# A change to a kernel

A Trainium2 kernel in raw Bass. Each change is traced through the code before it is run; then its result is given, and at the end why.

## The inputs

From the reference program:

~~~python
kernel_name = 'mk_seq_preln_d1_jaxref_r4_1ec1fd'
~~~

The reference program's inputs, by name, type and shape:

~~~text
L0_attn_u: float32 [2, 4096, 256]
L0_attn_W_in: float32 [4640, 256]
L0_attn_conv_w: float32 [4352, 4]
L0_attn_conv_b: float32 [4352]
L0_attn_z_bias: float32 [256]
L0_attn_D: float32 [32]
L0_attn_W_out: float32 [256, 256]
L0_ffn_weight: float32 [256, 256]
L0_ffn_bias: float32 [256]
L0_ffn_delta_w: float32 [256, 8]
L0_ffn_delta_act: float32 [1]
~~~

## The kernel

This version passes the check below. Parts that the changes do not touch are left out, as marked.

~~~python
from contextlib import ExitStack
import concourse.bass as bass
from concourse import mybir
ALU = mybir.AluOpType
ACT = mybir.ActivationFunctionType
F32, F16, BF16, I32 = mybir.dt.float32, mybir.dt.float16, mybir.dt.bfloat16, mybir.dt.int32
AX = mybir.AxisListType
P = 128
D = 256
KT = D // P
NH = 32
HD = D // NH
NS = 64
T = 512
Q = 64
NC = T // Q
NSUB = T // P
NP = NH // 2
HALO = 4
HT = T // 2
# ... lines 21 to 33 left out
W_X, W_Z = NP, NP + 1
# ... lines 35 to 37 left out
class Steps:
    def __init__(self, sem, names, lead=0):
        self.sem, self.names, self.lead = sem, names.split(), lead
    def after(self, name, turn):
        return (turn + self.lead) * len(self.names) + self.names.index(name) + 1
    def turns(self, n):
        return (n + self.lead) * len(self.names)
class Dmas:
    def __init__(self, sem):
        self.sem = sem
    def done(self, n):
        return n * 16 + 16
def build(nc, u, w_in, conv_w, conv_b, z_bias, d_skip, w_out, f_w, f_b, f_dw, f_da, constf, constb, out):
    NB, L, _ = u.shape
    BPB = L // T
    NBLK = NB * BPB
# ... lines 54 to 56 left out
    with ExitStack() as ctx:
        def sb(name, shape, dt=F32):
            return ctx.enter_context(nc.sbuf_tensor(name, shape, dt))
        def sem(name):
            return ctx.enter_context(nc.semaphore(name))
        cs_d = nc.dram_tensor("cs_d", [NBLK, NH, 3, T], BF16).ap()
        ecs_d = nc.dram_tensor("ecs_d", [NBLK, NH, T], F32).ap()
        yd_d = nc.dram_tensor("yd_d", [NBLK, D, T], F32).ap()
        yo_d = nc.dram_tensor("yo_d", [NBLK, NP, P, P], F32).ap()
        CF = sb("CF", [P, constf.shape[1]])
# ... lines 67 to 69 left out
        MK4 = sb("MK4", [P, NP, NSUB])
# ... lines 71 to 73 left out
        WALL = sb("WALL", [P, NP + 2, 2, KT, 2, P], F16)
        WA = sb("WA", [P, KT, 2, P], F16)
        PAR = sb("PAR", [P, NP + 1, 2, 5])
        UNDO = sb("UNDO", [P, 40])
        ZB = sb("ZB", [P, 2])
        DSK = sb("DSK", [P, 2])
        WOT = sb("WOT", [P, 2, D])
        WQT = sb("WQT", [P, KT, 3, D], BF16)
        FBP = sb("FBP", [3, D], BF16)
# ... lines 83 to 89 stand in the diff
        GZ = [sb(f"GZ{e}", [P, 2, T]) for e in range(2)]
        ZS = sb("ZS", [P, 2, T])
        XD = sb("XD", [P, NSUB, NH * 32])
        XW = sb("XW", [P, NSUB, NH * 32])
        WDT = [sb(f"WDT{e}", [P, NSUB, NH]) for e in range(2)]
        AB = sb("AB", [P, 10, P])
        CSP = sb("CSP", [P, 3, P], BF16)
        DM = sb("DM", [P, NP, NSUB, 2])
        D0 = sb("D0", [P, NP, 2 * HD, CS])
        SCR = sb("SCR", [P, NP, 2 * HD, CS])
        BTK = sb("BTK", [P, NSUB, P])
# ... lines 101 to 103 left out
        RS = [sb(f"RS{e}", [KD, NC, Q], BF16) for e in range(2)]
        RM = [sb(f"RM{e}", [KD, NC, 2 * Q], BF16) for e in range(2)]
        YDO = sb("YDO", [P, 4, 2, HT])
# ... lines 107 to 113 stand in the diff
        XQ = sb("XQ", [P, 2 * D], BF16)
        XQT = sb("XQT", [P, 2 * KT, P], BF16)
        POW = sb("POW", [P, NSUB])
# ... lines 117 to 120 left out
        UC = EU[:, 2 * T:4 * T].rearrange("p (s d) -> p s d", s=NSUB)
        XR = [XRB[:, 0, :], XRB[:, 1, :]]
        WRB = [YDO[:, :, :, :].rearrange("p a b t -> p (a b t)").rearrange("p (n d) -> p n d", d=D),
               EU[:, :].rearrange("p (n d) -> p n d", d=D)]
        CWR = sb("CWR", [P, NP + 1, 2, 5])
# ... lines 126 to 131 left out
        FB = GZ[1][0:1, 0, 0:D]
        FBS = sb("FBS", [1, 3, D], BF16)
# ... lines 134 to 152 left out
        w_dve = Steps(sem("w_dve"), "max floor expo scale undo par")
        w_act = Steps(sem("w_act"), "scaled")
        t_pe = Steps(sem("t_pe"), "t")
        t_act = Steps(sem("t_act"), "high", lead=2)
        t_dve = Steps(sem("t_dve"), "low", lead=2)
        o_dve = Steps(sem("o_dve"), "wout amax floor expo inv step inv2 xs clip bits clamp up q wq wq2 wq3 "
                                    "p1 r1 p2 r2 p3")
# ... lines 160 to 167 stand in the diff
        a_pool = Steps(sem("a_pool"), "xw0 xw gz", lead=1)
        h_pe = Steps(sem("h_pe"), "xt d0", lead=1)
        h_act = Steps(sem("h_act"), "xd d0", lead=1)
        h_pool = Steps(sem("h_pool"), "xw0 xw xs", lead=1)
        f_pe = Steps(sem("f_pe"), "b c", lead=3)
        f_act = Steps(sem("f_act"), "b3 b2 c3 c2", lead=3)
        f_dve = Steps(sem("f_dve"), "b0 b1 c0 c1", lead=3)
        f_pool = Steps(sem("f_pool"), "b c", lead=3)
        b_pe = Steps(sem("b_pe"), "t s n d", lead=2)
        b_act = Steps(sem("b_act"), "btk lm", lead=2)
        b_dve = Steps(sem("b_dve"), "carry scan", lead=2)
# ... lines 179 to 190 stand in the diff
        def at(i):
            return bass.ds(i, 1)
        def conv_turn(b, v, last):
# ... lines 194 to 198 left out
        def run_blocks(engine, body):
            body(0, 0, c=False, tail=False)
            body(1, 1, tail=False)
            if UNROLLED:
                for b in range(2, NBLK - 2):
                    body(b, b % 2)
            else:
                with engine.Fori(0, (NBLK - 4) // 2) as k:
                    for p in range(2):
                        body(k * 2 + 2 + p, p)
            body(NBLK - 2, 0, ln=False)
            body(NBLK - 1, 1, a=False, ln=False)
        @blk.sync
        def _(sync):
            for dmas in (*st_out, st_cs, *st_y):
                sync.sem_inc(dmas.sem, dmas.done(0))
            def load_u(b):
                sync.wait_ge(a_pe.sem, a_pe.after("ut1", b - 1))
                sync.dma_start(LNU[:, :, :], u_v[b]).then_inc(ld_u, 16)
            def load_weights(c):
                if c >= 2:
                    sync.wait_ge(t_pe.sem, t_pe.after("t", 3 if c == 2 else 4 * c - 6))
                dst = WRB[c % 2]
                if c == 0:
                    sync.dma_start(dst[:, 0:2, :], w_in[0:D].rearrange("(t p) d -> p t d", p=P)).then_inc(ld_w[0], 16)
                    sync.dma_start(dst[:, 2:4, :], w_in[CH_Z:CH_Z + D].rearrange("(t p) d -> p t d", p=P)
                                   ).then_inc(ld_w[0], 16)
                    for s in range(NSUB):
                        sync.dma_start(dst[s * NH:(s + 1) * NH, 4, :], w_in[CH_A:CH_A + NH]).then_inc(ld_w[0], 16)
# ... lines 228 to 265 left out
            def store_y(b, j, g):
                e = j % 2
                sync.wait_ge(y_act.sem, y_act.after("ysb", g))
# ... lines 269 to 272 left out
            def store_sums(b):
# ... lines 274 to 278 left out
                sync.dma_start(ecs_d[b].rearrange("h (s t) -> s h t", s=NSUB), AB[:, 6, :]).then_inc(st_cs.sem, 16)
            def load_c(b):
# ... lines 281 to 286 left out
                for half in range(2):
                    cols = slice(half * HT, (half + 1) * HT)
                    for ct in range(2):
                        pairs = yo_d[b].rearrange("j (s r) t -> s j r t", s=NSUB)[:, ct * (NP // 2):(ct + 1) * (NP // 2)]
                        for s in range(2):
                            sync.dma_start(YO[half][:, ct, s * P:(s + 1) * P],
                                           pairs[half * 2 + s, :, 0:16, :]).then_inc(ld_y, 16)
                    sync.dma_start(YD[half], yd_d[b].rearrange("(c p) t -> p c t", p=P)[:, :, cols]).then_inc(ld_y, 16)
                sync.wait_ge(c_dve.sem, c_dve.after("res1", b - 1))
                sync.dma_start(UC, u_v[b]).then_inc(ld_uc, 16)
            def store_c(b, half):
                sync.wait_ge(c_dve.sem, c_dve.after(f"out{half}", b))
                sync.dma_start(out_v[b][half], XR[half].rearrange("p (s d) -> p s d", s=2)).then_inc(st_out[half].sem, 16)
# ... lines 300 to 319 left out
            sync.dma_start(LNU[:, :, :], u_v[0]).then_inc(ld_u, 16)
# ... lines 321 to 361 left out
            for half in range(2):
                sync.wait_ge(st_out[half].sem, st_out[half].done(NBLK))
# ... lines 364 to 370 left out
        def _(dve):
# ... lines 372 to 377 left out
            for steps in (t_dve, a_dve, b_dve, m_dve, c_dve):
                dve.sem_inc(steps.sem, steps.turns(0))
# ... lines 380 to 382 left out
            def l_stats(b, tiles):
                for s in tiles:
                    i = v_.bn_stats(STA[:, s, :], LNU[:, s, :])
                if NSUB - 1 in tiles:
                    i.then_inc(l_dve.sem, 1)
            def l_begin(b):
                dve.wait_ge(ld_u, b * 16 + 16)
            def l_sums(b):
                dve.wait_ge(l_dve.sem, l_dve.after("stats", b))
                for s in range(NSUB):
                    i = v_.bn_aggr(MVA[:, s, :], STA[:, s, :])
# ... lines 394 to 405 stand in the diff
                    dve.wait_ge(w_dve.sem, w_dve.after(name, c))
                amax, rs = WS[:, 0, 0:n], WS[:, 1, 0:n]
# ... lines 408 to 414 left out
                v_.tensor_scalar(rs.bitcast(I32), amax.bitcast(I32), -1.0, float((254 + W_EXP) << 23),
                                 ALU.mult, ALU.add).then_inc(w_dve.sem, 1)
# ... lines 417 to 420 left out
                if c == 0:
                    src, dst, back = CWR[:, W_X], PAR[:, W_X], undo[:, 0:2]
                else:
                    pairs = slice(c * 4 - 4, c * 4)
                    src = CWR[:, pairs].rearrange("p n t k -> p (n t) k")
                    dst = PAR[:, pairs].rearrange("p n t k -> p (n t) k")
# ... lines 427 to 431 left out
            def w_low(i):
                bank = ps[2][:, i % 2, :]
                dve.wait_ge(t_act.sem, t_act.after("high", i))
                if i == 2:
                    v_.tensor_tensor(WA[:, :, 1, :], bank[:, 0:D].rearrange("p (k m) -> p k m", k=KT), WA[:, :, 0, :],
                                     ALU.subtract).then_inc(t_dve.sem, 1)
                else:
                    dst = WALL[:, (W_X, W_Z, None, *range(NP))[i]]
                    v_.tensor_tensor(dst[:, :, :, 1, :], bank.rearrange("p (t k m) -> p t k m", t=2, k=KT),
                                     dst[:, :, :, 0, :], ALU.subtract).then_inc(t_dve.sem, 1)
            def conv_first(tv, tile, pair, dst):
                name = "bc"[tile]
                src = (psB, psC)[tile]
# ... lines 445 to 449 left out
                v_.scalar_tensor_tensor(t, tap(src, 1), par[:, 1:2], t, ALU.mult, ALU.add).then_inc(f_dve.sem, 1)
            def scan(b, j, g):
                if j == 0:
                    dve.wait_ge(a_act.sem, a_act.after("d0", b))
                if j == NP // 2:
                    dve.wait_ge(h_act.sem, h_act.after("d0", b))
                dve.wait_ge(b_pe.sem, b_pe.after("n", g))
                v_.tensor_tensor_scan(SCR[:, j].rearrange("n a c -> n (a c)"), D0[:, j].rearrange("n a c -> n (a c)"),
                                      psN, 0.0, ALU.mult, ALU.add).then_inc(b_dve.sem, 1)
# ... lines 459 to 462 left out
            def masked(g):
                dve.wait_ge(b_pe.sem, b_pe.after("s", g))
                dve.wait_ge(b_act.sem, b_act.after("lm", g))
                v_.tensor_tensor(halves(MM[:, :]), psS, halves(LM[:, :]), ALU.mult).then_inc(m_dve.sem, 1)
            def a_low(b, p, i):
                dve.wait_ge(a_pe.sem, a_pe.after(f"ut{i}", b))
                dve.wait_ge(a_act.sem, a_act.after(f"uh{i}", b))
                cols = slice(HALO + i * HT, HALO + (i + 1) * HT)
                v_.scalar_tensor_tensor(UT[p][:, :, 1, cols], split(psG, HT), U_SCALE, UT[p][:, :, 0, cols],
                                        ALU.mult, ALU.subtract).then_inc(a_dve.sem, 1)
            def a_halo(b, p):
                v_.tensor_scalar(UT[p][:, :, :, 0:HALO], UT[1 - p][:, :, :, T:T + HALO], keep[:, at(b * NP)], None,
                                 ALU.mult).then_inc(a_dve.sem, 1)
# ... lines 476 to 480 left out
            def a_relu(b):
                dve.wait_ge(a_act.sem, a_act.after("abs", b))
                v_.tensor_scalar(AB[:, 0, :], psG[:, 0:P], UNDO[:, 4:5], 0.0, ALU.mult, ALU.max).then_inc(a_dve.sem, 1)
            def a_sums(b):
                then = a_then(b)
                dve.wait_ge(a_act.sem, a_act.after("ln", b))
# ... lines 487 to 500 left out
            def a_chunks(b):
# ... lines 502 to 504 left out
                v_.tensor_tensor(DM[:, :, :, :].rearrange("h j s c -> h (j s) c"), ends,
                                 MK4[:, :, :].rearrange("h j s -> h (j s)").unsqueeze(2).broadcast_to([P, NP * NSUB, 2]),
                                 ALU.mult).then_inc(a_dve.sem, 1)
            def c_then(b):
                def then(ins, name):
                    ins.then_inc(c_dve.sem, 1)
                    dve.wait_ge(c_dve.sem, c_dve.after(name, b))
                return then
            def c_res(b, i):
# ... lines 514 to 516 left out
                v_.tensor_tensor(XR[i], psG, UC[:, 2 * i:2 * i + 2, :].rearrange("p s d -> p (s d)"), ALU.add
                                 ).then_inc(c_dve.sem, 1)
            def c_stats(b, i):
                dve.wait_ge(c_dve.sem, c_dve.after(f"res{i}", b))
                for s in range(2):
                    k = v_.bn_stats(STC[:, i, s, :], XR[i][:, s * D:(s + 1) * D])
                k.then_inc(c_dve.sem, 1)
            def c_sums(b, i):
                dve.wait_ge(c_dve.sem, c_dve.after(f"stats{i}", b))
                for s in range(2):
                    k = v_.bn_aggr(MVC[:, i, s, :], STC[:, i, s, :])
                k.then_inc(c_dve.sem, 1)
                dve.wait_ge(c_dve.sem, c_dve.after(f"aggr{i}", b))
                v_.tensor_scalar(VEC[:, i, :], MVC[:, i, :, 1], EPS, None, ALU.add).then_inc(c_dve.sem, 1)
            q_e, q_inv, q_step = QE[:, 0, :], QE[:, 1, :], QE[:, 2, :]
            def exponents(then, x, src):
                then(v_.tensor_reduce(q_e, split(src), AX.X, ALU.max, apply_absolute_value=True), "amax" + x)
                then(v_.tensor_scalar(q_e, q_e, TINY, None, ALU.max), "floor" + x)
                then(v_.tensor_scalar(q_e.bitcast(I32), q_e.bitcast(I32), EXPONENT, None, ALU.bitwise_and), "expo" + x)
                then(v_.tensor_scalar(q_inv.bitcast(I32), q_e.bitcast(I32), -1.0, float(256 << 23), ALU.mult, ALU.add),
# ... lines 537 to 539 left out
            def clipped(then, x):
                then(v_.tensor_scalar(QX[:, :], QX[:, :], 6.0, -6.0, ALU.min, ALU.max), "clip" + x)
            def round_bits(then, x):
                then(v_.tensor_scalar(QM[:, :].bitcast(I32), QX[:, :].bitcast(I32), EXPONENT, None, ALU.bitwise_and),
                     "bits" + x)
            def round_clamp(then, x):
                then(v_.tensor_scalar(QM[:, :], QM[:, :], 1.0, 4.0, ALU.max, ALU.min), "clamp" + x)
            def round_up(then, x):
# ... lines 548 to 561 stand in the diff
                                                  q_inv.unsqueeze(2).broadcast_to([P, 2 * NQB, QB]),
                                                  ALU.mult, ALU.mult), f"xs{i}")
                clipped(c_then(b), str(i))
            def c_quantised(b, i):
                dve.wait_ge(c_dve.sem, c_dve.after(f"q{i}", b))
# ... lines 567 to 570 left out
                v_.tensor_tensor(split(XQ[:, :]), split(QX[:, :]),
                                 q_step.unsqueeze(2).broadcast_to([P, 2 * NQB, QB]), ALU.mult).then_inc(c_dve.sem, 1)
            def c_out(b, i):
                dve.wait_ge(c_pe.sem, c_pe.after(f"ffn{i}", b))
                v_.tensor_tensor(XR[i], psG, XR[i], ALU.add).then_inc(c_dve.sem, 1)
# ... lines 576 to 578 left out
            def o_scale():
                dve.wait_ge(o_pe.sem, o_pe.after("wout", 0))
                o_then(v_.tensor_copy(WOT[:, :, :], split(psG, D)), "wout")
# ... lines 582 to 615 left out
            def body(b, p, a=True, c=True, tail=True, ln=True):
                g0 = b * NP
                for v in range(SLOTS):
# ... lines 619 to 680 left out
                    if v == 6 and ln:
                        l_begin(b + 2)
                        l_stats(b + 2, (0, 1))
                    if v == 7 and ln:
# ... lines 685 to 702 stand in the diff
                        o_round()
                    if v == 16 and not c:
                        o_parts()
            l_begin(0)
# ... lines 707 to 714 stand in the diff
            a_low(0, 0, 0)
            a_low(0, 0, 1)
            v_.memset(UT[0][:, :, :, 0:HALO], 0.0).then_inc(a_dve.sem, 1)
# ... lines 718 to 729 left out
            l_begin(1)
            l_stats(1, range(NSUB))
            l_sums(1)
# ... lines 733 to 740 stand in the diff
            bias_parts()
            carry(0, 0)
            run_blocks(dve, body)
            scan(NBLK - 1, NP - 1, NG - 1)
            masked(NG - 1)
            c_scale(NBLK - 2, 1)
            round_bits(c_then(NBLK - 2), "1")
            round_clamp(c_then(NBLK - 2), "1")
            round_up(c_then(NBLK - 2), "1")
            round_down(c_then(NBLK - 2), "1")
            c_quantised(NBLK - 2, 1)
            c_out(NBLK - 2, 1)
            t = NBLK - 1
            c_res(t, 0)
# ... lines 755 to 761 stand in the diff
            round_clamp(c_then(t), "0")
            round_up(c_then(t), "0")
# ... lines 764 to 770 stand in the diff
            round_clamp(c_then(t), "1")
            round_up(c_then(t), "1")
# ... lines 773 to 776 left out
        def _(pool):
            g_ = nc.gpsimd
            g_.memset(XW[:], 0.0)
            g_.memset(POW[:], -0.5).then_inc(zeroed, 1)
            for steps in (a_pool, h_pool, c_pool):
                pool.sem_inc(steps.sem, steps.turns(0))
            pool.sem_inc(f_pool.sem, f_pool.turns(-1))
            pool.wait_ge(zeroed, 2)
            def add_taps(tv, tile, dst):
# ... lines 786 to 793 stand in the diff
                x = XD[rows, :, :].rearrange("p s (h w) -> p s h w", w=32)
                w = XW[rows, :, :].rearrange("p s (h w) -> p s h w", w=32)
                return g_.tensor_tensor(w[:, :, heads, half:16:2], x[:, :, heads, half * 16:half * 16 + HD],
                                        WDT[p][rows, :, heads].unsqueeze(3).broadcast_to([Q, NSUB, NH // 2, HD]),
                                        ALU.mult)
            def weigh_halves(steps, b, p, ct):
                weighted(ct, 0, p).then_inc(steps.sem, 1)
                pool.wait_ge(steps.sem, steps.after("xw0", b))
                weighted(ct, 1, p).then_inc(steps.sem, 1)
                pool.wait_ge(steps.sem, steps.after("xw", b))
# ... lines 804 to 808 left out
            def h_weighted(b, p):
                pool.wait_ge(b_pe.sem, b_pe.after("n", b * NP - 1))
                pool.wait_ge(h_act.sem, h_act.after("xd", b))
# ... lines 812 to 818 left out
            def a_gate(b, p, ct):
                if ct == 0:
                    pool.wait_ge(a_act.sem, a_act.after("sig", b))
                i = g_.tensor_tensor(GZ[p][:, ct, :], GZ[p][:, ct, :], ZS[:, ct, :], ALU.mult)
                if ct:
                    i.then_inc(a_pool.sem, 1)
            def c_step(b, name, p, i):
                cols = slice(i * HT, (i + 1) * HT)
                if name == "yo":
                    pool.wait_ge(ld_y, (b + 1) * (Y_DMAS * 16))
                    ins = g_.tensor_tensor(YO[i], YO[i], ECS[:, :, cols], ALU.mult)
                elif name == "yd":
                    pool.wait_ge(c_pool.sem, c_pool.after(f"yo{i}", b))
                    ins = g_.tensor_tensor(YO[i], YO[i], YD[i], ALU.add)
                elif name == "yx":
                    pool.wait_ge(h_pool.sem, h_pool.after("xs", b))
                    pool.wait_ge(c_pool.sem, c_pool.after(f"yd{i}", b))
                    ins = g_.tensor_tensor(YO[i], YO[i], XC[p][:, :, cols], ALU.add)
                else:
                    pool.wait_ge(a_pool.sem, a_pool.after("gz", b))
                    pool.wait_ge(c_pool.sem, c_pool.after(f"yx{i}", b))
                    ins = g_.tensor_tensor(YO[i], YO[i], GZ[p][:, :, cols], ALU.mult)
# ... lines 841 to 850 stand in the diff
                    tv = conv_turn(b, v, not a)
                    if front == "X":
# ... lines 853 to 865 left out
                    if v == 9 and ln:
# ... lines 867 to 905 left out
            for i in range(2):
                for name in ("yo", "yd", "yx", "gate"):
                    c_step(NBLK - 1, name, 1, i)
            for i in range(2):
                c_root(NBLK - 1, i)
        @blk.scalar
        def _(act):
            a_ = nc.scalar
            act.wait_ge(ld_const, N_CONST * 16)
            a_.activation(FS[:, 0, 0:2 * NQB], FDW[:, :, :].rearrange("p a b -> p (a b)"), ACT.Tanh, scale=4.0)
            a_.activation(FS[:, 0, 2 * NQB:], FDA[:, :], ACT.Tanh, scale=4.0).then_inc(o_act.sem, 1)
            act.wait_ge(o_act.sem, o_act.after("tanh", 0))
            a_.activation(FS[:, 2, :], FS[:, 0, :], ACT.Exp, scale=-0.5 * LN2).then_inc(o_act.sem, 1)
            a_.activation(FS[:, 1, :], FS[:, 0, :], ACT.Exp, scale=0.5 * LN2).then_inc(o_act.sem, 1)
            a_.preload_act_table_set("natural_log_exp_and_others")
            for steps in (t_act, a_act, h_act, b_act, y_act, c_act):
                act.sem_inc(steps.sem, steps.turns(0))
            act.sem_inc(f_act.sem, f_act.turns(-1))
            def w_scaled(c, n):
                act.wait_ge(w_dve.sem, w_dve.after("scale", c))
                for i in range(n):
                    k = a_.activation(WRB[c % 2][:, i, :], WRB[c % 2][:, i, :], ACT.Copy, scale=WS[:, 1, i:i + 1])
                k.then_inc(w_act.sem, 1)
            def w_high(i):
                bank = ps[2][:, i % 2, :]
                act.wait_ge(t_pe.sem, t_pe.after("t", i))
                if i == 2:
                    a_.activation(WA[:, :, 0, :], bank[:, 0:D].rearrange("p (k m) -> p k m", k=KT), ACT.Copy
                                  ).then_inc(t_act.sem, 1)
                else:
                    dst = WALL[:, (W_X, W_Z, None, *range(NP))[i]]
                    a_.activation(dst[:, :, :, 0, :].rearrange("p t k m -> p (t k) m"),
                                  bank.rearrange("p (t m) -> p t m", m=P), ACT.Copy).then_inc(t_act.sem, 1)
            def conv_last(tv, tile, pair, dst):
                name = "bc"[tile]
                src = (psB, psC)[tile]
                par = PAR[:, pair, tile, :]
                act.wait_ge(f_pe.sem, f_pe.after(name, tv))
                a_.activation(halves(dst), tap(src, 3), ACT.Identity, bias=par[:, 4:5], scale=par[:, 3:4]
                              ).then_inc(f_act.sem, 1)
            def conv_next(tv, tile, pair):
                name = "bc"[tile]
                src = (psB, psC)[tile]
                par = PAR[:, pair, tile, :]
                act.wait_ge(f_pool.sem, f_pool.after(name, tv - 1))
                a_.activation(halves(TAP[tile][:, :]), tap(src, 2), ACT.Copy, scale=par[:, 2:3]
                              ).then_inc(f_act.sem, 1)
            def b_tokens(g):
                act.wait_ge(b_pe.sem, b_pe.after("t", g))
                a_.activation(BTK[:, :, :].rearrange("p s c -> p (s c)"), psT, ACT.Copy).then_inc(b_act.sem, 1)
            def decays(g):
                act.wait_ge(b_pe.sem, b_pe.after("d", g))
                act.wait_ge(m_dve.sem, m_dve.after("m", g - 1))
                a_.activation(LM[:, :], psT, ACT.Exp).then_inc(b_act.sem, 1)
            def outputs(j, g, n):
                e = j % 2
# ... lines 962 to 967 stand in the diff
                              ).then_inc(a_act.sem, 1)
            def a_abs(b):
                act.wait_ge(a_pe.sem, a_pe.after("a", b))
                a_.activation(AB[:, 1, :], psG[:, 0:P], ACT.Abs, scale=UNDO[:, 4:5]).then_inc(a_act.sem, 1)
            def a_logs(b):
                act.wait_ge(a_act.sem, a_act.after("abs", b))
                a_.activation(AB[:, 2, :], AB[:, 1, :], ACT.Exp, scale=-1.0).then_inc(a_act.sem, 1)
                act.wait_ge(a_act.sem, a_act.after("e", b))
                a_.activation(AB[:, 3, :], AB[:, 2, :], ACT.Ln, bias=1.0).then_inc(a_act.sem, 1)
            def a_decays(b):
                act.wait_ge(a_dve.sem, a_dve.after("tail", b))
                a_.activation(AB[:, 8, :], AB[:, 7, :], ACT.Exp).then_inc(a_act.sem, 1)
                act.wait_ge(st_cs.sem, st_cs.done(b * CS_DMAS))
                a_.activation(AB[:, 6, :], AB[:, 5, :], ACT.Exp).then_inc(a_act.sem, 1)
            def a_weights(b, p):
# ... lines 983 to 985 left out
                a_.activation(WDT[p][:, :, :].rearrange("p s h -> p (s h)"), psG[:, 0:P], ACT.Copy
                              ).then_inc(a_act.sem, 1)
            def decay_rows(ct):
                jobs = slice(ct * (NP // 2), (ct + 1) * (NP // 2))
                src = psG[:, 0:NP // 2 * NC].rearrange("n (j a c) -> n j a c", a=1, c=NC)
# ... lines 991 to 1010 left out
            def h_tokens(b):
# ... lines 1012 to 1014 left out
                token_rows(1).then_inc(h_act.sem, 1)
            def h_rows(b):
                act.wait_ge(b_dve.sem, b_dve.after("scan", b * NP - 1))
                act.wait_ge(h_pe.sem, h_pe.after("d0", b))
                decay_rows(1).then_inc(h_act.sem, 1)
            def a_z(b, p, ct):
                if ct == 0:
                    act.wait_ge(c_pool.sem, c_pool.after("gate1", b - 2) if not isinstance(b, int) or b >= 2 else 1)
                act.wait_ge(a_pe.sem, a_pe.after(f"z{ct}", b))
                a_.activation(halves(GZ[p][:, ct, :]), (psB, psC)[ct][:, :, 0:HT], ACT.Identity, bias=ZB[:, ct:ct + 1],
                              scale=UNDO[:, 2 + ct:3 + ct]).then_inc(a_act.sem, 1)
            def a_exp(b, p):
                act.wait_ge(a_pool.sem, a_pool.after("gz", b - 1))
                act.wait_ge(a_act.sem, a_act.after("z1", b))
                a_.activation(ZS[:, :, :], GZ[p][:, :, :], ACT.Exp, scale=-1.0).then_inc(a_act.sem, 1)
            def a_sigmoid(b):
                act.wait_ge(a_act.sem, a_act.after("ez", b))
                a_.activation(ZS[:, :, :], ZS[:, :, :], ACT.Ln, bias=1.0).then_inc(a_act.sem, 1)
                act.wait_ge(a_act.sem, a_act.after("lz", b))
                a_.activation(ZS[:, :, :], ZS[:, :, :], ACT.Exp, scale=-1.0).then_inc(a_act.sem, 1)
            def c_tokens(b, i):
# ... lines 1036 to 1040 left out
                a_.activation(XQT[:, :, :].rearrange("p k t -> p (k t)"), psGb, ACT.Copy).then_inc(c_act.sem, 1)
            def body(b, p, a=True, c=True, tail=True, ln=True):
                g0 = b * NP
                for v in range(SLOTS):
# ... lines 1045 to 1052 left out
                    if front == "X":
                        if a:
                            if c:
                                act.wait_ge(c_pool.sem, c_pool.after("gate1", b - 1))
# ... lines 1057 to 1078 left out
                    if v == 4:
                        h_rows(b)
                    if v == 5 and a:
# ... lines 1082 to 1087 stand in the diff
                        a_tokens(b + 1)
                    if v == 15 and c:
                        c_tokens(b - 1, 0)
# ... lines 1091 to 1106 left out
                        a_logs(b + 1)
                    if v == 6 and a:
                        a_weights(b + 1, 1 - p)
# ... lines 1110 to 1115 stand in the diff
            a_high(0, 0, 1)
            w_scaled(1, 8)
            a_abs(0)
# ... lines 1119 to 1131 left out
            for i in range(7, 11):
                w_high(i)
            a_z(0, 0, 0)
# ... lines 1135 to 1140 stand in the diff
            w_scaled(4, 8)
            for i in range(15, 19):
                w_high(i)
            act.wait_ge(w_dve.sem, w_dve.after("par", 4))
            run_blocks(act, body)
            b_tokens(NG - 1)
            outputs(NP - 2, NG - 2, (NG // 2 - 1) * YST_DMAS)
# ... lines 1148 to 1153 stand in the diff
        def _(pe):
            mm = nc.tensor.matmul
            pe.wait_ge(ld_const, N_CONST * 16)
            pe.sem_inc(f_pe.sem, f_pe.turns(-1))
            for steps in (h_pe, b_pe, y_pe, c_pe):
                pe.sem_inc(steps.sem, steps.turns(0))
            def transpose(dst, src, idt=None):
                return nc.tensor.transpose(dst, src, (ident if idt is None else idt))
# ... lines 1162 to 1171 left out
            def products(dst, w, utp, cols, quadrant=False):
# ... lines 1173 to 1187 left out
            def tokens(tv, e, g):
                pe.wait_ge(f_pool.sem, f_pool.after("b", tv))
                pe.wait_ge(b_act.sem, b_act.after("lm", g - 1))
# ... lines 1191 to 1193 left out
            def states(b, j, g):
# ... lines 1195 to 1199 left out
                pe.wait_ge(b_act.sem, b_act.after("btk", g))
# ... lines 1201 to 1216 left out
            def scores(tv, e, g):
                pe.wait_ge(f_pool.sem, f_pool.after("c", tv))
                pe.wait_ge(y_act.sem, y_act.after("ysb", g - 1))
# ... lines 1220 to 1227 left out
            def outputs(b, j, g):
# ... lines 1229 to 1231 left out
                if j == NP // 2:
                    pe.wait_ge(h_act.sem, h_act.after("xd", b))
                pe.wait_ge(y_act.sem, y_act.after("ysb", g - 1))
                pe.wait_ge(m_dve.sem, m_dve.after("m", g))
                for half in range(2):
                    for sub in range(NSUB):
                        t = sub * P + half * Q
                        mm(psY[sub * 32:sub * 32 + 16, Q + half * Q:2 * Q + half * Q], SCR[:, j, :, 2 * sub + half],
                           BC[e][:, 1, t:t + Q], start=True, stop=True)
                for hh in range(2):
                    for sub in range(NSUB):
                        base = j * 64 + hh * 24
                        i = mm(psY[sub * 32:(sub + 1) * 32, 0:Q], XD[:, sub, base:base + 32],
# ... lines 1245 to 1251 stand in the diff
                                      LNU[:, i * 2 + s, k * P:(k + 1) * P])
                x.then_inc(a_pe.sem, 1)
            def a_project(b, p):
                pe.wait_ge(a_act.sem, a_act.after("uh1", b))
                pe.wait_ge(a_dve.sem, a_dve.after("ul1", b))
                for s in range(NSUB):
                    i = products(psG[s * NH:(s + 1) * NH, 0:P], WA[:, :, :, 0:NH], UT[p],
                                 slice(HALO + s * P, HALO + (s + 1) * P), quadrant=True)
# ... lines 1260 to 1263 left out
            def decay_ends(ct, steps):
                jobs = slice(ct * (NP // 2), (ct + 1) * (NP // 2))
                mm(psG[:, 0:NP // 2 * NC], SELH[:, :], DM[:, jobs, :, :].rearrange("h j s c -> h (j s c)"),
                   start=True, stop=True).then_inc(steps.sem, 1)
# ... lines 1268 to 1272 left out
            def x_transpose(p, ct, steps):
                for s in range(NSUB):
                    i = transpose(psG[:, s * P:(s + 1) * P], XC[p][:, ct, s * P:(s + 1) * P])
                i.then_inc(steps.sem, 1)
            def c_project(b, i):
                pe.wait_ge(c_pool.sem, c_pool.after(f"gate{i}", b))
# ... lines 1279 to 1283 left out
            def c_transpose(b, i):
                pe.wait_ge(c_dve.sem, c_dve.after(f"xq{i}", b))
# ... lines 1286 to 1288 left out
            def c_linear(b, i):
                pe.wait_ge(c_act.sem, c_act.after(f"xqt{i}", b))
                for s in range(2):
                    dst = psG[:, s * D:(s + 1) * D]
# ... lines 1293 to 1298 left out
            def body(b, p, a=True, c=True, tail=True, ln=True):
                g0 = b * NP
                def first(v):
                    if v == 0 and a:
                        if tail:
                            pe.wait_ge(c_dve.sem, c_dve.after("out0", b - 2))
# ... lines 1305 to 1315 left out
                    if v == 3:
# ... lines 1317 to 1319 left out
                        else:
                            pe.wait_ge(c_dve.sem, c_dve.after("out0", b - 2))
                        pe.wait_ge(f_pool.sem, f_pool.after("c", -1 if first_block(b) else conv_turn(b - 1, 10, False)))
                        x_transpose(p, 1, h_pe)
                    if v == 4:
                        pe.wait_ge(h_act.sem, h_act.after("xd", b))
                        h_rows(b)
                    if v == 9 and c:
                        if tail:
                            pe.wait_ge(c_dve.sem, c_dve.after("out1", b - 2))
# ... lines 1330 to 1333 left out
                    if v == 11 and c:
                        pe.wait_ge(c_dve.sem, c_dve.after("res0", b - 1))
                        c_project(b - 1, 1)
                    if v == 12 and a:
                        if c:
                            pe.wait_ge(c_dve.sem, c_dve.after("res1", b - 1))
# ... lines 1340 to 1346 left out
                    if v == 15 and c:
                        if a:
                            pe.wait_ge(a_act.sem, a_act.after("xd", b + 1))
                        else:
                            pe.wait_ge(c_dve.sem, c_dve.after("res1", b - 1))
# ... lines 1352 to 1363 left out
                def second(v):
                    if v == 5 and a:
                        pe.wait_ge(h_act.sem, h_act.after("d0", b))
                        a_weights(b + 1)
                    if v == 6 and tail:
                        if a:
                            pe.wait_ge(a_act.sem, a_act.after("wdt", b + 1))
                        else:
                            pe.wait_ge(h_act.sem, h_act.after("d0", b))
# ... lines 1373 to 1473 left out
            pe.wait_ge(c_dve.sem, c_dve.after("out0", last - 1))
# ... lines 1475 to 1477 left out
            pe.wait_ge(c_dve.sem, c_dve.after("out1", last - 1))
            c_project(last, 0)
            pe.wait_ge(c_dve.sem, c_dve.after("res0", last))
            c_project(last, 1)
            pe.wait_ge(c_dve.sem, c_dve.after("res1", last))
            c_transpose(last, 0)
            c_linear(last, 0)
            pe.wait_ge(c_dve.sem, c_dve.after("out0", last))
# ... lines 1486 to 1519 left out
        args.append(nc.dram_tensor(name, a.shape, mybir.dt.from_np(a.dtype), kind="ExternalInput").ap())
# ... lines 1521 to 1530 left out
~~~

## The check

Each version is built for the chip and then run in the instruction-level simulator with its race detector on. The run must end, and the outputs must be finite and agree with the reference within bounds. A version can fail by a data race, a semaphore race, a deadlock, NaN or inf, wrong values, a read of memory that it has not written, or a refusal by the build. The simulator fills memory that was never written with NaN and refuses most reads of bytes that still belong to an earlier tile. The race detector takes semaphore waits and drains, with what follows from them, as order. Queue order serves between TensorE's matmuls and transposes, except in the row-tile case below; on another engine it does not order a compute instruction's write after an earlier compute instruction's read, whatever the distance. It also counts as data races, when nothing orders them, two engines on one PSUM bank and 32-partition quadrant, reads included; two matmuls from different row tiles of one tiling mode into one bank and quadrant; and two Pool instructions in which different Q7 cores both read or both write the same 16 partitions, the cores being counted from each operand's start partition. A wait on an engine's compute instruction covers its earlier compute instructions. Most reads of SBUF or PSUM bytes last written under another tensor's name are refused, padding included.

## Change 1, to the kernel above

~~~diff
--- before.py
+++ after.py
@@ -83,7 +83,7 @@
         UT = [sb(f"UT{e}", [P, KT, 2, HALO + T], F16) for e in range(2)]
         LNU = sb("LNU", [P, NSUB, D])
         STA, MVA = sb("STA", [P, NSUB, 6]), sb("MVA", [P, NSUB, 2])
-        VEA, RSTDA = sb("VEA", [P, NSUB]), sb("RSTDA", [P, NSUB])
+        VEA, RSTDA, NBA = sb("VEA", [P, NSUB]), sb("RSTDA", [P, NSUB]), sb("NBA", [P, NSUB])
         BC = [sb(f"BC{e}", [P, 2, T]) for e in range(2)]
         TAP = [sb(f"TAP{i}", [P, T]) for i in range(2)]
         XC = [sb(f"XC{e}", [P, 2, T]) for e in range(2)]
@@ -107,7 +107,7 @@
         EU = sb("EU", [P, 4 * T])
         XRB = sb("XRB", [P, 2, 2 * D])
         STC, MVC = sb("STC", [P, 2, 2, 6]), sb("MVC", [P, 2, 2, 2])
-        VEC, RSTDC = sb("VEC", [P, 2, 2]), sb("RSTDC", [P, 2, 2])
+        VEC, RSTDC, NBC = sb("VEC", [P, 2, 2]), sb("RSTDC", [P, 2, 2]), sb("NBC", [P, 2, 2])
         QX = sb("QX", [P, 2 * D])
         QM = sb("QM", [P, 2 * D])
         QE = sb("QE", [P, 3, 2 * NQB])
@@ -160,8 +160,9 @@
         r_dve = Steps(sem("r_dve"), "b1 s1 b2 s2 b3")
         o_act = Steps(sem("o_act"), "tanh down up")
         o_pe = Steps(sem("o_pe"), "wout wq")
-        l_dve = Steps(sem("l_dve"), "stats aggr eps norm0 norm1")
-        l_pool = Steps(sem("l_pool"), "rstd")
+        l_dve = Steps(sem("l_dve"), "stats aggr eps")
+        l_act = Steps(sem("l_act"), "norm0 norm1")
+        l_pool = Steps(sem("l_pool"), "rstd shift")
         a_pe = Steps(sem("a_pe"), "ut0 ut1 a wdt d0 xt z0 z1")
         a_act = Steps(sem("a_act"), "uh0 uh1 abs e ln wd ecs wdt d0 xd z0 z1 ez lz sig", lead=1)
         a_dve = Steps(sem("a_dve"), "ul0 ul1 halo relu dt cs tail p1 r1 p2 r2 p3 dm", lead=1)
@@ -179,12 +180,13 @@
         m_dve = Steps(sem("m_dve"), "m", lead=2)
         y_pe = Steps(sem("y_pe"), "y", lead=2)
         y_act = Steps(sem("y_act"), "ysb", lead=2)
-        c_dve = Steps(sem("c_dve"), "res0 stats0 aggr0 eps0 res1 norm0 amax0 floor0 expo0 inv0 step0 xs0 clip0 stats1 "
-                                    "bits0 clamp0 up0 q0 xq0 aggr1 eps1 norm1 amax1 floor1 expo1 inv1 step1 "
+        c_dve = Steps(sem("c_dve"), "res0 stats0 aggr0 eps0 res1 amax0 floor0 expo0 inv0 step0 xs0 clip0 stats1 "
+                                    "bits0 clamp0 up0 q0 xq0 aggr1 eps1 amax1 floor1 expo1 inv1 step1 "
                                     "out0 xs1 clip1 bits1 clamp1 up1 q1 xq1 out1", lead=1)
         c_act = Steps(sem("c_act"), "xqt0 xqt1", lead=1)
+        n_act = Steps(sem("n_act"), "norm0 norm1", lead=1)
         c_pe = Steps(sem("c_pe"), "wot0 wot1 xqt0 ffn0 xqt1 ffn1", lead=1)
-        c_pool = Steps(sem("c_pool"), "yo0 yd0 yx0 gate0 yo1 yd1 yx1 gate1 rstd0 rstd1", lead=1)
+        c_pool = Steps(sem("c_pool"), "yo0 yd0 yx0 gate0 yo1 yd1 yx1 gate1 rstd0 shift0 rstd1 shift1", lead=1)
         blk = ctx.enter_context(nc.Block())
         N_CONST = 8 + 2 * NSUB + 3
         N_RC = 8
@@ -394,12 +396,6 @@
                 i.then_inc(l_dve.sem, 1)
                 dve.wait_ge(l_dve.sem, l_dve.after("aggr", b))
                 v_.tensor_scalar(VEA[:, :], MVA[:, :, 1], EPS, None, ALU.add).then_inc(l_dve.sem, 1)
-            def l_norm(b, half):
-                dve.wait_ge(l_pool.sem, l_pool.after("rstd", b))
-                for s in (half * 2, half * 2 + 1):
-                    i = v_.tensor_scalar(LNU[:, s, :], LNU[:, s, :], MVA[:, s, 0:1], RSTDA[:, s:s + 1],
-                                         ALU.subtract, ALU.mult)
-                i.then_inc(l_dve.sem, 1)
             def w_scales(c, n):
                 def then(ins, name):
                     ins.then_inc(w_dve.sem, 1)
@@ -548,14 +544,8 @@
                 then(v_.scalar_tensor_tensor(QX[:, :], QM[:, :], MAGIC, QX[:, :], ALU.mult, ALU.add), "up" + x)
             def round_down(then, x):
                 then(v_.scalar_tensor_tensor(QX[:, :], QM[:, :], -MAGIC, QX[:, :], ALU.mult, ALU.add), "q" + x)
-            def c_norm(b, i):
-                dve.wait_ge(c_pool.sem, c_pool.after(f"rstd{i}", b))
-                for s in range(2):
-                    cols = slice(s * D, (s + 1) * D)
-                    k = v_.tensor_scalar(QX[:, cols], XR[i][:, cols], MVC[:, i, s, 0:1], RSTDC[:, i, s:s + 1],
-                                         ALU.subtract, ALU.mult)
-                k.then_inc(c_dve.sem, 1)
-                dve.wait_ge(c_dve.sem, c_dve.after(f"norm{i}", b))
+            def c_exponents(b, i):
+                dve.wait_ge(n_act.sem, n_act.after(f"norm{i}", b))
                 exponents(c_then(b), str(i), QX[:, :])
             def c_scale(b, i):
                 c_then(b)(v_.scalar_tensor_tensor(split(QX[:, :]), split(QX[:, :]), FS[:, 2, 2 * NQB:2 * NQB + 1],
@@ -685,18 +675,14 @@
                         l_stats(b + 2, (2, 3))
                     if v == 8 and ln:
                         l_sums(b + 2)
-                    if v == 9 and ln:
-                        l_norm(b + 2, 0)
-                    if v == 10 and ln:
-                        l_norm(b + 2, 1)
                     if v == 12 and c:
-                        c_norm(b - 1, 0)
+                        c_exponents(b - 1, 0)
                     if v == 14 and c:
                         round_up(c_then(b - 1), "0")
                         round_down(c_then(b - 1), "0")
                         c_quantised(b - 1, 0)
                     if v == 16 and c:
-                        c_norm(b - 1, 1)
+                        c_exponents(b - 1, 1)
                     if v == 7 and not c:
                         o_scale()
                     if v == 11 and not c:
@@ -707,8 +693,6 @@
             l_stats(0, range(NSUB))
             l_sums(0)
             w_scales(0, 5)
-            l_norm(0, 0)
-            l_norm(0, 1)
             w_low(0)
             w_low(1)
             w_low(2)
@@ -733,8 +717,6 @@
             w_scales(3, 8)
             for i in range(11, 15):
                 w_low(i)
-            l_norm(1, 0)
-            l_norm(1, 1)
             w_scales(4, 8)
             for i in range(15, 19):
                 w_low(i)
@@ -755,7 +737,7 @@
             c_stats(t, 0)
             c_sums(t, 0)
             c_res(t, 1)
-            c_norm(t, 0)
+            c_exponents(t, 0)
             c_scale(t, 0)
             c_stats(t, 1)
             round_bits(c_then(t), "0")
@@ -764,7 +746,7 @@
             round_down(c_then(t), "0")
             c_quantised(t, 0)
             c_sums(t, 1)
-            c_norm(t, 1)
+            c_exponents(t, 1)
             c_out(t, 0)
             c_scale(t, 1)
             round_bits(c_then(t), "1")
@@ -786,8 +768,10 @@
                 name = "bc"[tile]
                 pool.wait_ge(f_dve.sem, f_dve.after(name + "1", tv))
                 g_.tensor_tensor(dst, dst, TAP[tile][:, :], ALU.add).then_inc(f_pool.sem, 1)
-            def root(dst, src, steps):
-                g_.tensor_tensor(dst, src, POW[:, 0:src.shape[1]], ALU.pow).then_inc(steps.sem, 1)
+            def root(dst, shift, mean, var, steps, name, turn):
+                g_.tensor_tensor(dst, var, POW[:, 0:var.shape[1]], ALU.pow).then_inc(steps.sem, 1)
+                pool.wait_ge(steps.sem, steps.after(name, turn))
+                g_.scalar_tensor_tensor(shift, mean, -1.0, dst, ALU.mult, ALU.mult).then_inc(steps.sem, 1)
             def weighted(ct, half, p):
                 rows = slice(half * Q, (half + 1) * Q)
                 heads = slice(ct * (NH // 2), (ct + 1) * (NH // 2))
@@ -841,10 +825,10 @@
                 ins.then_inc(c_pool.sem, 1)
             def c_root(b, i):
                 pool.wait_ge(c_dve.sem, c_dve.after(f"eps{i}", b))
-                root(RSTDC[:, i, :], VEC[:, i, :], c_pool)
+                root(RSTDC[:, i, :], NBC[:, i, :], MVC[:, i, :, 0], VEC[:, i, :], c_pool, f"rstd{i}", b)
             def l_root(b):
                 pool.wait_ge(l_dve.sem, l_dve.after("eps", b))
-                root(RSTDA[:, :], VEA[:, :], l_pool)
+                root(RSTDA[:, :], NBA[:, :], MVA[:, :, 0], VEA[:, :], l_pool, "rstd", b)
             def body(b, p, a=True, c=True, tail=True, ln=True):
                 for v in range(SLOTS):
                     front = FRONT[v]
@@ -962,6 +946,23 @@
                 act.wait_ge(st_y[e].sem, st_y[e].done(n))
                 act.wait_ge(y_pe.sem, y_pe.after("y", g))
                 a_.activation(YSB[e][:, :], psY, ACT.Copy).then_inc(y_act.sem, 1)
+            def l_norm(b, half):
+                act.wait_ge(l_pool.sem, l_pool.after("shift", b))
+                for s in (half * 2, half * 2 + 1):
+                    i = a_.activation(LNU[:, s, :], LNU[:, s, :], ACT.Identity, bias=NBA[:, s:s + 1],
+                                      scale=RSTDA[:, s:s + 1])
+                i.then_inc(l_act.sem, 1)
+            def c_norm(b, i):
+                if i:
+                    act.wait_ge(c_dve.sem, c_dve.after("xq0", b))
+                else:
+                    act.wait_ge(c_dve.sem, c_dve.after("xq1", b - 1))
+                act.wait_ge(c_pool.sem, c_pool.after(f"shift{i}", b))
+                for s in range(2):
+                    cols = slice(s * D, (s + 1) * D)
+                    k = a_.activation(QX[:, cols], XR[i][:, cols], ACT.Identity, bias=NBC[:, i, s:s + 1],
+                                      scale=RSTDC[:, i, s:s + 1])
+                k.then_inc(n_act.sem, 1)
             def a_high(b, p, i):
                 act.wait_ge(a_pe.sem, a_pe.after(f"ut{i}", b))
                 a_.activation(UT[p][:, :, 0, HALO + i * HT:HALO + (i + 1) * HT], split(psG, HT), ACT.Copy, scale=U_SCALE
@@ -1082,6 +1083,14 @@
                         a_decays(b + 1)
                     if v == 7 and tail:
                         c_tokens(b - 2, 1)
+                    if v == 10 and ln:
+                        l_norm(b + 2, 0)
+                    if v == 11 and ln:
+                        l_norm(b + 2, 1)
+                    if v == 12 and c:
+                        c_norm(b - 1, 0)
+                    if v == 16 and c:
+                        c_norm(b - 1, 1)
                     if v == 12 and a:
                         a_rows(b + 1)
                     if v == 13 and a:
@@ -1110,6 +1119,8 @@
                     if v == 15 and a:
                         a_sigmoid(b + 1)
             w_scaled(0, 5)
+            l_norm(0, 0)
+            l_norm(0, 1)
             for i in range(3):
                 w_high(i)
             a_high(0, 0, 0)
@@ -1135,6 +1146,8 @@
             a_z(0, 0, 1)
             a_exp(0, 0)
             a_sigmoid(0)
+            l_norm(1, 0)
+            l_norm(1, 1)
             w_scaled(3, 8)
             for i in range(11, 15):
                 w_high(i)
@@ -1148,6 +1161,8 @@
             decays(NG - 1)
             outputs(NP - 1, NG - 1, (NG // 2 - 1) * YST_DMAS)
             c_tokens(NBLK - 2, 1)
+            c_norm(NBLK - 1, 0)
+            c_norm(NBLK - 1, 1)
             c_tokens(NBLK - 1, 0)
             c_tokens(NBLK - 1, 1)
         @blk.tensor
@@ -1245,7 +1260,7 @@
                                MM[:, (hh * NSUB + sub) * Q:(hh * NSUB + sub + 1) * Q], start=hh == 0, stop=hh == 1)
                 i.then_inc(y_pe.sem, 1)
             def u_transpose(b, i):
-                pe.wait_ge(l_dve.sem, l_dve.after("norm1" if i else "norm0", b))
+                pe.wait_ge(l_act.sem, l_act.after(f"norm{i}", b))
                 for s in range(2):
                     for k in range(KT):
                         x = transpose(psG[:, k * HT + s * P:k * HT + (s + 1) * P],
~~~

### Trace

1. The diff, hunk by hunk.
- Allocations: `NBA` [P,4], and `NBC` [P,2,2].
- `l_dve` shrinks to 3 names. `l_act` is new with "norm0 norm1", lead 0. `l_pool` becomes "rstd shift".
- `c_dve` loses norm0 and norm1. `n_act` is new with "norm0 norm1", lead=1. `c_pool` gains shift0 and shift1.
- The DVE `l_norm` is removed. `c_norm` becomes `c_exponents`, which waits on `n_act`.
- The DVE body, prologue and tail calls follow that change.
- Pool `root` now writes rstd, waits for it, then writes shift through `scalar_tensor_tensor`. `c_root` and `l_root` pass the extra operands.
- ACT gains `l_norm` (LNU in place) and `c_norm` (XR to QX), called in the body at v 10, 11, 12 and 16, in the prologue and in the tail.
- PE `u_transpose` waits on `l_act`.

2. Space and operands. NBA and NBC add 16 bytes per partition each, so growth is small. `POW` is [P,4], and `var.shape[1]` is 4 or 2, which fits. The Pool operands are all SBUF and start at partition 0. `mean` is `MVA[:, :, 0]` (P by 4, step 2) or `MVC[:, i, :, 0]` (P by 2), matching dst and shift. The ACT operands are SBUF with [P,1] fp32 bias and scale, a form the Trainium skill's ScalarE page gives for ACTIVATE. Algebra: rstd*x + (-mean*rstd) equals (x-mean)*rstd, so the values agree.

3. Pool `root`: could shift read a stale rstd? `g_.tensor_tensor(dst, var, ...).then_inc`, then `pool.wait_ge(steps.sem, steps.after(name, turn))`. For l_pool with turn 0 the target is 1; for c_pool with rstd0 and turn 0 it is 12+9 = 21. The list has 12 names, and `pool.sem_inc(steps.sem, steps.turns(0))` for c_pool gives 12; eight steps bring 20, and rstd0 makes 21. This closes.

4. MVA and VEA reuse. DVE no longer waits on l_pool, so can `bn_aggr(MVA)` for b+1 overtake Pool's reads for b? `l_begin(b+1)` waits `ld_u`. The sync queue's `load_u` waits `a_pe.after("ut1", b)`, `u_transpose(b,1)` waits `l_act` norm1 at 2b+2, and ACT `l_norm` waits `l_pool` shift at 2b+2. That chain places both Pool reads before the next load, hence before the next aggr and eps. The same chain covers ACT's reads of RSTDA and NBA before Pool rewrites them. This closes, with the order of the sync calls themselves in left-out lines.

5. LNU in place. bn_stats reads it, then ACT overwrites it. ACT waits shift(b), Pool waits `l_dve.after("eps", b)` = 3b+3, and DVE eps follows its stats wait at 3b+1. The transposes wait 2b+1 and 2b+2 on `l_act`. l_act has lead 0, so it needs no starting increment: l_norm(0,0) gives 1, and l_norm(0,1) gives 2. This closes.

6. Prologue order. DVE does `l_sums(0)` and then `w_scales(0, 5)`. ACT does `w_scaled(0, 5)` and then l_norm(0,0), with no cycle between them. DVE runs `l_sums(1)` before `w_scales(3, 8)`, and ACT runs l_norm(1,·) before `w_scaled(3, 8)`, which is also consistent. The Pool calls of `l_root(0)` and `l_root(1)` are in left-out lines.

7. QX written by ACT. For turn 0, c_norm(0,0) in body(1) at v 12 waits `c_dve.after("xq1", -1)`. c_dve now has 34 names, and xq1 is the 33rd, so the target is 33. `dve.sem_inc` starts it at 34, which passes. Could the o_ steps in body(0) still be using QX? ACT also waits c_pool shift0(0) = 12+10 = 22. Pool waited c_dve eps0(0) = 34+4 = 38, issued by DVE after body(0)'s o_ calls, and a wait covers the engine's earlier instructions. This closes.

8. XR. ACT reads `XR[i]`, and DVE `c_out` rewrites it later. DVE would first have waited on `n_act` norm{i}, so the read is ordered. MVC, VEC, RSTDC and NBC for turn b+1 are likewise reached only after that DVE wait. These races close provided the n_act waits can be met.

9. Are the n_act counts right? The declaration is `n_act = Steps(sem("n_act"), "norm0 norm1", lead=1)`. `after` returns `(turn + self.lead) * len(self.names) + index + 1`, so norm0 of turn 0 is (0+1)*2+0+1 = 3, and norm1 of turn 0 is 4. A lead of 1 needs the semaphore raised by turns(0) = 2 at the start.

Where is that done? On ACT the printed line is `for steps in (t_act, a_act, h_act, b_act, y_act, c_act):` with `act.sem_inc(steps.sem, steps.turns(0))`. `n_act` is not in the tuple, and the diff does not touch it. The DVE tuple is (t_dve, a_dve, b_dve, m_dve, c_dve), Pool's is (a_pool, h_pool, c_pool), and PE's is (h_pe, b_pe, y_pe, c_pe). Could a left-out line do it? The name n_act is new in this diff and occurs in it only at the declaration, in `dve.wait_ge(n_act.sem, ...)` and in `k.then_inc(n_act.sem, 1)`. An unchanged line cannot name it, so the semaphore starts at 0.

10. Running it. In body(0), c=False, so there is no c_norm and no c_exponents. In body(1) at v 12, ACT c_norm(0,0) passes its waits (33 and 22), writes QX and raises n_act to 1. DVE at v 12 calls c_exponents(0,0), which waits n_act >= 3 and stays there with c_dve at 34+5 = 39 (res1).

Can ACT supply two more? Its next increment is c_norm(0,1) at v 16, which waits `c_dve.after("xq0", 0)` = 34+18 = 52. Only DVE can supply that, and DVE is stopped at 39. So n_act can never pass 1, and the target of 3 is out of reach. No other engine increments n_act.

11. Remaining places. The tail calls c_norm(NBLK-1, 0) and c_norm(NBLK-1, 1) on ACT before c_tokens(NBLK-1, 0). c_norm(·,1) needs xq0, which DVE makes before any xqt, so the tail alone has no cycle. It is not reached. The table set is unaffected in kind: Identity is a filler function present in every set, as the Trainium skill's ScalarE page says.

12. Weighing. The chains for LNU, MVA, QX and XR close, so no race is found ahead of body(1). The missing starting increment of 2 on `n_act` is certain on every schedule: DVE waits for 3 with 1 present, and ACT's next increment depends on DVE. The forecast is a deadlock at the first c_exponents.

Verdict before the run: it deadlocks (chance of passing: 2 in 100).

### Result

The version was refused by the build.

~~~text
ValueError: I-7729: Engine Pool is invalid for TensorScalarPtr instruction. Must be DVE. A scalar_tensor_tensor runs only on the Vector engine (DVE), and the compiler refuses the program. Use nc.vector.scalar_tensor_tensor
  line 758, in build: @blk.gpsimd
  line 881, in _: l_root(0)
  line 831, in l_root: root(RSTDA[:, :], NBA[:, :], MVA[:, :, 0], VEA[:, :], l_pool, "rstd", b)
  line 774, in root: g_.scalar_tensor_tensor(shift, mean, -1.0, dst, ALU.mult, ALU.mult).then_inc(steps.sem, 1)
~~~

## Trying a fix

The message says that a `scalar_tensor_tensor` runs only on DVE, and that Pool was given one when `l_root(0)` called `root`. The change set it off with the line `g_.scalar_tensor_tensor(shift, mean, -1.0, dst, ALU.mult, ALU.mult)`; `c_root` goes through the same line. Pool's other printed arithmetic is `tensor_tensor`, so this repair supplies the negated mean as a tensor. DVE can write it into `NBA` and `NBC` just ahead of the eps instruction, whose wait covers it on Pool, with no new step or memory; Pool then multiplies by rstd in place. The refusal also hides the deadlock of step 9: `n_act` starts at 0 while `lead=1` makes the first wait 3. ACT's tuple of starting increments has to name `n_act`.

~~~diff
--- before.py
+++ after.py
@@ -396,4 +396,5 @@
                 i.then_inc(l_dve.sem, 1)
                 dve.wait_ge(l_dve.sem, l_dve.after("aggr", b))
+                v_.tensor_scalar(NBA[:, :], MVA[:, :, 0], -1.0, None, ALU.mult)
                 v_.tensor_scalar(VEA[:, :], MVA[:, :, 1], EPS, None, ALU.add).then_inc(l_dve.sem, 1)
             def w_scales(c, n):
@@ -524,4 +525,5 @@
                 k.then_inc(c_dve.sem, 1)
                 dve.wait_ge(c_dve.sem, c_dve.after(f"aggr{i}", b))
+                v_.tensor_scalar(NBC[:, i, :], MVC[:, i, :, 0], -1.0, None, ALU.mult)
                 v_.tensor_scalar(VEC[:, i, :], MVC[:, i, :, 1], EPS, None, ALU.add).then_inc(c_dve.sem, 1)
             q_e, q_inv, q_step = QE[:, 0, :], QE[:, 1, :], QE[:, 2, :]
@@ -769,8 +771,8 @@
                 pool.wait_ge(f_dve.sem, f_dve.after(name + "1", tv))
                 g_.tensor_tensor(dst, dst, TAP[tile][:, :], ALU.add).then_inc(f_pool.sem, 1)
-            def root(dst, shift, mean, var, steps, name, turn):
+            def root(dst, shift, var, steps, name, turn):
                 g_.tensor_tensor(dst, var, POW[:, 0:var.shape[1]], ALU.pow).then_inc(steps.sem, 1)
                 pool.wait_ge(steps.sem, steps.after(name, turn))
-                g_.scalar_tensor_tensor(shift, mean, -1.0, dst, ALU.mult, ALU.mult).then_inc(steps.sem, 1)
+                g_.tensor_tensor(shift, shift, dst, ALU.mult).then_inc(steps.sem, 1)
             def weighted(ct, half, p):
                 rows = slice(half * Q, (half + 1) * Q)
@@ -826,8 +828,8 @@
             def c_root(b, i):
                 pool.wait_ge(c_dve.sem, c_dve.after(f"eps{i}", b))
-                root(RSTDC[:, i, :], NBC[:, i, :], MVC[:, i, :, 0], VEC[:, i, :], c_pool, f"rstd{i}", b)
+                root(RSTDC[:, i, :], NBC[:, i, :], VEC[:, i, :], c_pool, f"rstd{i}", b)
             def l_root(b):
                 pool.wait_ge(l_dve.sem, l_dve.after("eps", b))
-                root(RSTDA[:, :], NBA[:, :], MVA[:, :, 0], VEA[:, :], l_pool, "rstd", b)
+                root(RSTDA[:, :], NBA[:, :], VEA[:, :], l_pool, "rstd", b)
             def body(b, p, a=True, c=True, tail=True, ln=True):
                 for v in range(SLOTS):
@@ -903,5 +905,5 @@
             a_.activation(FS[:, 1, :], FS[:, 0, :], ACT.Exp, scale=0.5 * LN2).then_inc(o_act.sem, 1)
             a_.preload_act_table_set("natural_log_exp_and_others")
-            for steps in (t_act, a_act, h_act, b_act, y_act, c_act):
+            for steps in (t_act, a_act, h_act, b_act, y_act, c_act, n_act):
                 act.sem_inc(steps.sem, steps.turns(0))
             act.sem_inc(f_act.sem, f_act.turns(-1))
~~~

`root` is left with `tensor_tensor` only, and `n_act` starts at 2, so c_norm(0,0) raises it to the awaited 3. The new DVE writes follow the aggr waits and need ACT to have read the old shifts: the next `ld_u` orders that for `NBA`, DVE's own `n_act` wait for `NBC`. Step counts and space stay unchanged. The remaining risk is a cycle through left-out calls on Pool or ACT, which is less likely than a pass. Chance of passing: 81 in 100.

The patched version passed the check.

The run confirms that the build accepts Pool's `tensor_tensor` and that the check finds no deadlock or race in the patched version, which was not run on a chip. The patch cures the fault. It leaves a small part of the normalisation, the negated means, on DVE, as one short instruction in each of `l_sums` and `c_sums`. The `n_act` line was not tested alone. `root` is the one printed place of the slip.

## Why change 1 failed

Which engine has an instruction decides the case, and the rule comes from the message: a `scalar_tensor_tensor` belongs to the Vector engine. Shapes, memory and start partitions play no part. Before the change Pool's `root` held a single `tensor_tensor`, and DVE subtracted the mean itself in `tensor_scalar`, so Pool needed no such form.

For the second fault the rule is that a semaphore with a lead has to be raised at the start to the count on which its first turn builds: `turns(0)` for `n_act`, as for `c_act`, and `turns(-1)` for `f_act`.

On a chip. The build refuses this version, so no program exists and nothing reaches a chip.

The trace in hindsight. Step 2 went wrong. It says that the Pool operands "are all SBUF and start at partition 0", and goes on to the algebra. It checked memory and shape and assumed that Pool has the instruction itself. The printed code gave a warning: each other `scalar_tensor_tensor` in it is issued through `v_` on DVE, while the printed Pool work uses `memset` and `tensor_tensor`. That pattern raises the question; the engine rule in the message answers it.

Steps 9 and 10 recount a real second fault correctly, but no run shows it, because the build stops first. The patched version does not have it, since `n_act` is in ACT's tuple there. Step 12 ranked the deadlock first only because the build refusal was missed.

To carry over. When a change adds an instruction on an engine that has not issued that kind before, check that the engine has the instruction before checking operands, values and waits. In particular, a `scalar_tensor_tensor` on Pool is refused by the build.
